# A change to a kernel

A Trainium2 kernel in raw Bass. Each change is traced through the code before it is run; then its result is given, and at the end why.

## The inputs

From the reference program:

~~~python
kernel_name = 'mk_early_fusion_d1_tok_img768_r4_b605f3'
~~~

The reference program's inputs, by name, type and shape:

~~~text
x: float32 [32, 3, 96, 96]
txt: float32 [32, 128, 192]
L0_tok_ln_gamma: float32 [3840]
L0_tok_ln_beta: float32 [3840]
L0_tok_W: float32 [192, 3840]
L0_tok_b: float32 [192]
L0_attn_w_key: float32 [512, 192]
L0_attn_w_value: float32 [512, 192]
L0_attn_w_query: float32 [512, 192]
L0_attn_w_gate: float32 [8, 192]
L0_attn_w_out: float32 [192, 512]
L0_ffn_norm_w: float32 [192]
L0_ffn_router_w: float32 [8, 192]
L0_ffn_gate_w: float32 [8, 384, 192]
L0_ffn_up_w: float32 [8, 384, 192]
L0_ffn_down_w: float32 [8, 192, 384]
~~~

## The kernel

This version passes the check below. Parts that the changes do not touch are left out, as marked.

~~~python
from contextlib import ExitStack
import concourse.bass as bass
from concourse import mybir
ALU = mybir.AluOpType
ACT = mybir.ActivationFunctionType
AX = mybir.AxisListType
F32 = mybir.dt.float32
F32R = mybir.dt.float32r
BF16 = mybir.dt.bfloat16
I32 = mybir.dt.int32
U32 = mybir.dt.uint32
P = 128
B = 32
D = 192
DH = 96
GRID = 6
NPATCH = GRID * GRID
CH = 3
PARTS = 5
PFEAT = 16 * 16 * PARTS * CH
SEQ = 164
TQ = 4
TILES = SEQ // TQ
PTILES = NPATCH // TQ
CHUNK = 16
CT_TILES = CHUNK // TQ
CHUNKS = -(-SEQ // CHUNK)
NH = 8
DK = 64
SPAD = CHUNKS * CHUNK
NE = 8
DE = 384
FC = DE // P
REGION = TILES * P + P
SLOTS = TILES * 2 + NE
TAB = SLOTS + 2
D1 = P
D2 = D - P
LN_EPS = 1e-5
RMS_EPS = 1e-6
DECAY = 0.95
WRITE = 0.1
C_KEY, C_TOK = 0, CHUNKS
C_MASK = C_TOK + TILES
C_STAT = C_MASK + CHUNK
C_EXP = C_STAT + 24
C_SLOT = C_EXP + NE
C_ALL = C_SLOT + TAB
class Steps:
    def __init__(self, eng, sem):
        self.eng, self.sem, self.base, self.n = eng, sem, 0, 0
    def mark(self, ins):
        self.n += 1
        return ins.then_inc(self.sem, 1)
    def wait(self):
        self.eng.wait_ge(self.sem, self.base + self.n)
    def wait_apart(self):
        self.wait()
        self.eng.nop(nofuse=True)
    def link(self, ins):
        self.mark(ins)
        self.wait()
    def enter(self, trip, per_trip):
        self.start, self.per = self.base + self.n, per_trip
        self.base, self.n = trip * per_trip + self.start, 0
    def leave(self, trips):
        assert self.n == self.per, (self.n, self.per)
        self.base, self.n = self.start + trips * self.per, 0
def build(nc, x, txt, gamma, beta, W, bias, w_key, w_value, w_query, w_gate, w_out,
          norm_w, router_w, gate_w, up_w, down_w, consts, out):
    with ExitStack() as ctx:
        ctx.enter_context(nc.allow_non_contiguous_dma("small transposed parameters"))
        base0 = nc.sbuf_base + (-nc.sbuf_base) % 64
        top = [base0]
        def at(name, shape, dt, offset):
            return nc.alloc_sbuf_tensor_at(name, shape, dt, offset=offset)
        def room(nbytes):
            a = top[0]
            top[0] = a + nbytes + (-nbytes) % 32
            assert top[0] <= nc.sbuf_usable_end, (name_of, top[0])
            return a
        name_of = "sbuf"
        def sb(name, shape, dt=F32):
            n = 4 if dt != BF16 else 2
            for s in shape[1:]:
                n *= s
            return at(name, shape, dt, room(n))
        def sem(name):
            return ctx.enter_context(nc.semaphore(name))
        r_img = room(CH * 64 * 64 * 4)
# ... lines 91 to 113 left out
        hres = at("hres", [P, TILES * D], F32, r_hres)
# ... lines 115 to 120 left out
        r_act = room(2 * 2 * SPAD * NH * 4)
# ... lines 122 to 124 left out
        strip = [at(f"strip{i}", [P, CH, 4, P], F32, r_act + 6144 + 6144 * i) for i in range(2)]
        raw_d1 = at("raw_d1", [D1, NE, DE], F32, r_tail)
        raw_d2 = at("raw_d2", [D2, NE, DE], F32, r_act)
        xs = [at(f"xs{i}", [P, 2 * P], F32, r_act + 12288 + 1024 * i) for i in range(2)]
        r_ffn = r_xt + NE * FC * D * 4
        xh = [at(f"xh{i}", [P, 2 * P], F32R, r_ffn + 1024 * i) for i in range(2)]
        xl = [at(f"xl{i}", [P, 2 * P], F32R, r_ffn + 2048 + 1024 * i) for i in range(2)]
        sg = [at(f"sg{i}", [P, DE], F32, r_ffn + 4096 + 1536 * i) for i in range(2)]
        hh = [at(f"hh{i}", [P, DE], F32, r_ffn + 7168 + 1536 * i) for i in range(2)]
        hth = [at(f"hth{i}", [P, DE], F32R, r_ffn + 10240 + 1536 * i) for i in range(2)]
        htl = [at(f"htl{i}", [P, DE], F32R, r_ffn + 13312 + 1536 * i) for i in range(2)]
        ysb = [at(f"ysb{i}", [P, D], F32, r_ffn + 16384 + 768 * i) for i in range(2)]
        yg = [[at(f"yg{i}_{k}", [P, D], F32, r_act + 768 * (2 * i + k)) for k in range(2)] for i in range(4)]
        ofin = [at(f"ofin{i}", [P, D], F32, r_act + 6144 + 768 * i) for i in range(4)]
        oacc = [at(f"oacc{i}", [P, D], F32, r_act + 9216 + 768 * i) for i in range(4)]
        cst = sb("cst", [P, C_ALL])
        ident = sb("ident", [P, P])
        ltri = sb("ltri", [P, P], BF16)
# ... lines 143 to 164 left out
        idxf = sb("idxf", [P, TILES * 2])
        rankf = sb("rankf", [P, TILES * 2])
        r_small = room(4 * 1024)
# ... lines 168 to 174 left out
        posu = [sb(f"posu{p}", [P, 8], U32) for p in range(2)]
        arow = sb("arow", [P, D])
        crow = sb("crow", [P, D])
        xf = [[at(f"xf{p}_{j}", [P, D], F32, r_img + 43008 + 768 * (4 * p + j)) for j in range(4)] for p in range(2)]
        h2 = [[at(f"h2_{p}_{j}", [P, D], F32, r_img + 20480 * p + 768 * j) for j in range(4)] for p in range(2)]
        kc = [at(f"kc{p}", [DH, 4, P], F32, r_img + 16384 + 2048 * p) for p in range(2)]
        x0 = [at(f"x0_{j}", [P, D], F32, r_img + 4096 + 768 * j) for j in range(2)]
        x0n = [at(f"x0n_{j}", [P, D], F32, r_img + 6144 + 768 * j) for j in range(2)]
        x0T = at("x0T", [DH, 2, SPAD], F32, r_img + 8192)
        zrow = at("zrow", [P, D], F32, r_small + 3072)
        tmp = [at(f"tmp{i}", [P, D], F32, r_small + 768 * i) for i in range(2)]
        top_small, top[0] = top[0], r_act + 14336
        tab = sb("tab", [P, 2, TAB], I32)
        slotf = sb("slotf", [P, 3, TAB])
        tabf = sb("tabf", [P, TAB, NE])
        ypj = at("ypj", [P, TILES * 2, NE], F32, top[0] - TAB * NE * 4)
        ct = sb("ct", [P, 8, NE])
        cti = sb("cti", [P, 2, NE], I32)
        wts = sb("wts", [P, TILES * 2])
        esum = sb("esum", [P, TILES])
        ypos = sb("ypos", [P, TILES * 2])
        yposu = sb("yposu", [P, TILES * 2], U32)
        assert top[0] <= r_act + 2 * 2 * SPAD * NH * 4
        top[0] = top_small
        ygi = [sb(f"ygi{i}", [P, 2], U32) for i in range(4)]
        disp = nc.dram_tensor("disp", [(NE + 1) * REGION, D], F32, kind="Internal").ap()
        ydram = nc.dram_tensor("ydram", [SLOTS * P, D], F32, kind="Internal").ap()
        bank = [ctx.enter_context(nc.psum_tensor(f"bank{i}", [P, 512], F32)) for i in range(8)]
        s_attw, s_wraw, s_gam, s_bet, s_cst, s_par = (sem(n) for n in (
            "attn_weights_in", "patch_weights_in", "gamma_in", "beta_in", "consts_in", "params_in"))
# ... lines 205 to 223 left out
        s_o, s_h2, s_nu, s_ns = sem("attn_mm"), sem("h2_ready"), sem("state_mm"), sem("state_ready")
# ... lines 225 to 230 left out
        s_xs = [sem(f"xs_in{i}") for i in range(2)]
        s_ys = [sem(f"y_stored{i}") for i in range(2)]
        s_xst, s_xh, s_xlo, s_gu, s_sg, s_hh = (sem(n) for n in (
            "xsT_mm", "xsT_high", "xsT_low", "gate_up_mm", "silu", "hidden"))
        s_ht, s_hth, s_htl, s_dn, s_y = (sem(n) for n in (
            "hiddenT_mm", "hiddenT_high", "hiddenT_low", "down_mm", "y_ready"))
        s_exp, s_w, s_yp = sem("softmax_exp"), sem("weights_ready"), sem("y_positions")
        s_ygi = sem("gather_index")
        s_yg = [sem(f"gathered{i}") for i in range(4)]
        s_fin = sem("final_ready")
        s_out = [sem(f"out_stored{i}") for i in range(4)]
        txt_q = txt.rearrange("b (n q) d -> q b n d", q=TQ)
        out_t = out.rearrange("b s d -> s b d")
        hres3 = hres.rearrange("p (n d) -> p n d", d=D)
        block = ctx.enter_context(nc.Block())
        def part_of(dr, s):
            return (1 if s == 0 else 3) if dr <= 0 else (4 if s == 0 else 2)
        wv5 = wraw[:].rearrange("p m (y x c) -> p m y x c", y=16, x=16)
        def pipeline(eng, step, parts, ahead):
            first, last = -max(ahead), SLOTS - 1 - min(ahead)
            lo = -min(ahead) + (-min(ahead)) % 2
            n = (SLOTS - max(ahead) - lo) // 2
            def there(k):
                return "".join(p for p, a in zip(parts, ahead) if 0 <= k + a < SLOTS)
            for k in range(first, lo):
                step(k, k % 2, there(k))
            with eng.Fori(0, n) as i:
                for b in range(2):
                    step(2 * i + (lo + b), b)
            for k in range(lo + 2 * n, last + 1):
                step(k, k % 2, there(k))
        def around(c):
            def tiles(k):
                return min(CT_TILES, TILES - CT_TILES * k) if 0 <= k < CHUNKS else 0
            return tuple(tiles(c + k) if isinstance(c, int) else CT_TILES for k in (-1, 1, 2))
        def experts_out(eng, side):
            done = s_eout[side]
            for n in range(32 + 12):
                eng.wait_ge(s_et, n + 1)
                b = bank[n % 4]
                if n < 32:
                    col, half, rows = DE * (n // 2), n % 2, (D1, D2)[n % 2]
                    src, nw = b[0:rows, 0:DE], nwab[0:rows, half:half + 1]
                    hi = (wb if half else wa_h)[0:rows, col:col + DE]
                    lo = wb[D2:P, col:col + DE] if half else wa_l[:, col:col + DE]
                    if side:
                        ins = nc.scalar.activation(hi, src, ACT.Copy, scale=nw)
                    else:
                        eng.wait_ge(s_eout[1], n + 1)
                        ins = nc.vector.scalar_tensor_tensor(out=lo, in0=src, scalar=nw, in1=hi.bitcast(F32),
                                                             op0=ALU.mult, op1=ALU.subtract)
                else:
                    col = 2 * D * (n - 32)
                    hi, lo = wd_h[:, col:col + 2 * D], wd_l[:, col:col + 2 * D]
                    if side:
                        ins = nc.scalar.copy(hi, b[:, 0:2 * D])
                    else:
                        eng.wait_ge(s_eout[1], n + 1)
                        ins = nc.vector.tensor_tensor(lo, b[:, 0:2 * D], hi.bitcast(F32), ALU.subtract)
                ins.then_inc(done, 1)
        @block.sync
        def _(sp):
            sp.dma_start(wraw[:], W.rearrange("(m p) f -> p m f", p=DH)).then_inc(s_wraw, 16)
            sp.dma_start(bet[:], beta.partition_broadcast(DH)).then_inc(s_bet, 16)
            sp.dma_start(gam[:], gamma.partition_broadcast(DH)).then_inc(s_gam, 16)
            for c in range(CH):
                for ih in range(2):
                    for jh in range(2):
                        q = 32 * (2 * ih + jh)
                        r0, c0 = 8 - 8 * ih, 8 - 8 * jh
                        sp.dma_start(img[q:q + 32, c, r0:r0 + 56, c0:c0 + 56],
                                     x[:, c, 40 * ih:40 * ih + 56, 40 * jh:40 * jh + 56]).then_inc(s_img, 16)
            sp.wait_ge(s_wprep, 1)
            for q in range(TQ):
                sp.dma_start(hres3[32 * q:32 * q + 32, PTILES:TILES, :], txt_q[q]).then_inc(s_txt, 16)
            sp.wait_ge(s_it, 32)
            sp.wait_ge(s_sq, 18)
            sp.dma_start(x0[0][:], txt[0]).then_inc(s_x0, 16)
            sp.wait_ge(s_ptok, PTILES)
            for q in range(TQ):
                sp.dma_start(x0[1][PTILES * q:PTILES * q + PTILES, :],
                             hres3[32 * q:32 * q + 1, 0:PTILES, :]).then_inc(s_x0, 16)
            sp.wait_ge(s_pat, PTILES)
            sp.dma_start(raw_g[:], gate_w.rearrange("e (c f) d -> f (e c) d", f=P)).then_inc(s_rawg, 16)
            sp.dma_start(raw_u[:], up_w.rearrange("e (c f) d -> f (e c) d", f=P)).then_inc(s_rawg, 16)
            sp.wait_ge(s_kc, CHUNKS)
            sp.dma_start(raw_d2[:], down_w[:, D1:D].rearrange("e p f -> p e f")).then_inc(s_rawd, 16)
            sp.wait_ge(s_lg, CHUNKS)
            sp.dma_start(raw_d1[:], down_w[:, 0:D1].rearrange("e p f -> p e f")).then_inc(s_rawd, 16)
            sp.wait_ge(s_tab, 1)
            for e in range(NE):
                n = sp.value_load(cti[0:1, 1, e:e + 1], min_val=0, max_val=TILES * P)
                sp.dma_start(disp[bass.ds(n + e * REGION, P), :], zrow[:]).then_inc(s_zf, 16)
            sp.dma_start(disp[NE * REGION:NE * REGION + P, :], zrow[:]).then_inc(s_zf, 16)
            sp.wait_ge(s_zf, 16 * (NE + 1))
            for p in range(2):
                for j in range(4):
                    n = len([c for c in range(p, CHUNKS, 2) if 4 * c + j < TILES])
                    sp.wait_ge(s_scat[p][j], 32 * n)
            def load_slot(s, b, first=False):
                if not first:
                    sp.wait_ge(s_xst, s - 1)
                row = sp.value_load(tab[0:1, 0, bass.ds(s, 1)], min_val=0, max_val=NE * REGION)
                sp.dma_start(xs[b][:, 0:D], disp[bass.ds(row, P), :]).then_inc(s_xs[b], 16)
                sp.dma_start(xs[b][:, D:2 * P], disp[bass.ds(row, P), D1:D]).then_inc(s_xs[b], 16)
            load_slot(0, 0, True)
            load_slot(1, 1, True)
            with sp.Fori(0, SLOTS // 2 - 1) as i:
                for b in range(2):
                    load_slot(2 * i + 2 + b, b)
            def store_out(n, j):
                sp.wait_ge(s_fin, n + 1)
                sp.dma_start(out_t[bass.ds(n * TQ, TQ)], ofin[j][:]).then_inc(s_out[j], 16)
            with sp.Fori(0, TILES // 4) as i:
                for j in range(4):
                    store_out(4 * i + j, j)
            store_out(TILES - 1, 0)
            for j in range(4):
                sp.wait_ge(s_out[j], 16 * len(range(j, TILES, 4)) + 16)
        @block.scalar
        def _(act):
            steps = Steps(act, s_act)
# ... lines 353 to 355 left out
            act.dma_start(woraw[:], w_out.rearrange("(m p) f -> p m f", p=DH)).then_inc(s_attw, 16)
            act.dma_start(cst[:], consts).then_inc(s_cst, 16)
            act.dma_start(biasc[:], bias.rearrange("(m p) -> p m", p=DH)).then_inc(s_par, 16)
            act.dma_start(nwc[:], norm_w.rearrange("(m p) -> p m", p=DH)).then_inc(s_par, 16)
            act.dma_start(nwab[:, 0:1], norm_w[0:D1].unsqueeze(1)).then_inc(s_par, 16)
            act.dma_start(nwab[0:D2, 1:2], norm_w[D1:D].unsqueeze(1)).then_inc(s_par, 16)
            for m in range(2):
                act.dma_start(wgT[:, m, :], w_gate[:, DH * m:DH * m + DH].rearrange("h p -> p h")).then_inc(s_par, 16)
# ... lines 364 to 407 left out
            def std1(c, nt):
                act.wait_ge(s_v1, c + 1)
                nc.scalar.activation(sc[:, 4:4 + nt], sc[:, 0:nt], ACT.Sqrt).then_inc(s_sd1, 1)
            def norm1(c, nt):
                act.wait_ge(s_r1, c + 1)
                for j in range(nt):
                    nc.scalar.activation(xn[j][:], hres[:, bass.ds((4 * c + j) * D, D)], ACT.Identity,
                                         scale=sc[:, 8 + j:9 + j], bias=sc[:, 12 + j:13 + j]).then_inc(s_xn, 1)
            def xT_out(c, par, nt):
                for k in range(-(-nt // 2)):
                    act.wait_ge(s_t, 2 * c + k + 1)
                    w = P * min(2, nt - 2 * k)
                    nc.scalar.copy(xT[par][:, :, 256 * k:256 * k + w],
                                   bank[1 + k][0:DH, :].rearrange("p (m s) -> p m s", m=2)[:, :, 0:w]).then_inc(s_xT, 1)
            def xfT_out(c, nt):
                for k in range(-(-nt // 2)):
                    act.wait_ge(s_t2, 2 * c + k + 1)
                    w = P * min(2, nt - 2 * k)
                    nc.scalar.copy(xfT[:, :, 256 * k:256 * k + w],
                                   bank[1 + k][0:DH, :].rearrange("p (m s) -> p m s", m=2)[:, :, 0:w]).then_inc(s_xfT, 1)
            def std2(c):
                act.wait_ge(s_v2, c + 1)
                nc.scalar.activation(sd2[:, 8:16], sd2[:, 0:8], ACT.Sqrt).then_inc(s_sd2, 1)
            def norm2(c, par, uses, nt):
                act.wait_ge(s_s2, c + 1)
                for j in range(nt):
                    if uses is not None:
                        act.wait_ge(s_scat[par][j], 32 * uses)
                    nc.scalar.activation(xf[par][j][:], h2[par][j][:], ACT.Identity,
                                         scale=sd2[:, 24 + j:25 + j], bias=sd2[:, 28 + j:29 + j]).then_inc(s_xf, 1)
            def keys(c, par, first=False):
                if not first:
                    act.wait_ge(s_rt, c - 1)
                for k, t in enumerate((keysT, valsT)):
                    ins = nc.scalar.copy(kc[par][:, 2 * k:2 * k + 2, :],
                                         t[:].rearrange("p m c s -> p m (c s)")[:, :, bass.ds(c * P, P)])
                ins.then_inc(s_kc, 1)
            def rows(c):
                act.wait_ge(s_rt, c + 1)
                nc.scalar.activation(crow[:], bank[7][:, D:2 * D], ACT.Copy, scale=kgate[:, bass.ds(c, 1)]).then_inc(s_cr, 1)
                nc.scalar.copy(arow[:], bank[7][:, 0:D]).then_inc(s_ar, 1)
# ... lines 449 to 482 left out
            experts_out(act, 1)
            act.wait_ge(s_w, 1)
            nc.scalar.activation(top8[:], top8[:], ACT.Exp).then_inc(s_exp, 1)
            def step(k, b, parts="xsht"):
                if "x" in parts:
                    act.wait_ge(s_xst, k + 3)
                    nc.scalar.copy(xh[b][:], bank[5][:, 0:2 * P]).then_inc(s_xh, 1)
                if "s" in parts:
                    act.wait_ge(s_gu, k + 2)
                    nc.scalar.activation(sg[1 - b][:], bank[2 * (1 - b)][:, 0:DE], ACT.Silu).then_inc(s_sg, 1)
                if "h" in parts:
                    act.wait_ge(s_ht, k + 1)
                    nc.scalar.copy(hth[b][:], bank[4][:, 0:DE]).then_inc(s_hth, 1)
                if "t" in parts:
                    act.wait_ge(s_y, k - 1)
                    act.dma_start(ydram[bass.ds((k - 2) * P, P), :], ysb[b][:]).then_inc(s_ys[b], 16)
            pipeline(act, step, "xsht", (2, 1, 0, -2))
        @block.gpsimd
        def _(pool):
            pool.memset(ident[:], 0.0).then_inc(s_pool, 1)
            pool.memset(onesb[:], 1.0).then_inc(s_pool, 1)
            pool.memset(ltri[:], 1.0).then_inc(s_pool, 1)
            pool.wait_ge(s_pool, 3)
            pool.affine_select(out=ident[:], in_=ident[:], compare_op=ALU.not_equal, fill=1.0, base=0,
                               pattern=[[-1, P]], channel_multiplier=1)
            pool.affine_select(out=ltri[:], in_=ltri[:], compare_op=ALU.is_gt, fill=0.0, base=0,
                               pattern=[[1, P]], channel_multiplier=-1).then_inc(s_cons, 1)
            pool.wait_ge(s_img, 16 * 12)
            pool.wait_ge(s_border, 1)
            for r in range(8):
                if r >= 2:
                    pool.wait_ge(s_it, 4 * (r - 1))
                for c in range(CH):
                    ins = pool.tensor_copy(strip[r % 2][:, c].rearrange("p m (y x) -> p m y x", y=8),
                                           img[:, c, 8 * r:8 * r + 8, :].rearrange("p y (m x) -> p m y x", m=4))
                ins.then_inc(s_strip, 1)
            def scatter(c, par, nt):
                pool.wait_ge(s_pos, c + 1)
                for j in range(nt):
                    pool.wait_ge(s_xf, 4 * c + j + 1)
                    pool.nop(nofuse=True)
                    for k in range(2):
                        pool.indirect_dma_start(disp, bass.IndirectOffsetOnAxis(
                            ap=posu[par][:, 2 * j + k:2 * j + k + 1], axis=0), xf[par][j][:], None
                            ).then_inc(s_scat[par][j], 16)
            with pool.Fori(0, 4) as i:
                scatter(2 * i, 0, 4)
                scatter(2 * i + 1, 1, 4)
            scatter(8, 0, 4)
            scatter(9, 1, 4)
            scatter(10, 0, 1)
            for b in range(2):
                pool.wait_ge(s_ys[b], 16 * SLOTS // 2 + 16)
            def gather(n, j, reuse):
                pool.wait_ge(s_ygi, n + 1)
                if reuse is not None:
                    pool.wait_ge(s_fin, reuse)
                pool.nop(nofuse=True)
                for k in range(2):
                    pool.indirect_dma_start(yg[j][k][:], None, ydram, bass.IndirectOffsetOnAxis(
                        ap=ygi[j][:, k:k + 1], axis=0)).then_inc(s_yg[j], 16)
            for j in range(4):
                gather(j, j, None)
            with pool.Fori(1, TILES // 4) as i:
                for j in range(4):
                    gather(4 * i + j, j, 4 * i + j - 3)
            gather(TILES - 1, 0, TILES - 4)
        @block.tensor
        def _(pe):
            pe.wait_ge(s_cons, 1)
# ... lines 553 to 653 left out
            def ranks(c, nt):
                pe.wait_ge(s_e, c + 1)
                w = 8 * nt
                pe.matmul(bank[3][:, 64:64 + w], ltri[:], eb[:, 0:nt, :], start=True, stop=False)
                pe.matmul(bank[3][:, 64:64 + w], onesb[:], ecum[:, 0:nt, :], start=False, stop=True).then_inc(s_pf, 1)
            def attend(c, par, tiles):
                for j in tiles:
                    o = bank[5 + j // 2][:, D * (j % 2):D * (j % 2) + D]
                    for m in range(2):
                        pe.matmul(o, xT[par][:, m, P * j:P * j + P], nst[:, m, :], start=(m == 0), stop=False)
                    pe.matmul(o, sm[:, P * j:P * j + P], crow[:], start=False, stop=True).then_inc(s_o, 1)
# ... lines 665 to 717 left out
            for n in range(44):
                if n >= 4:
                    pe.wait_ge(s_eout[0], n - 3)
                if n == 24:
                    for p in range(2):
                        for j in range(4):
                            pe.wait_ge(s_scat[p][j], 32 * len([c for c in range(p, CHUNKS, 2) if 4 * c + j < TILES]))
                b = bank[n % 4]
                if n < 32:
# ... lines 727 to 745 left out
            def step(k, b, parts="xght"):
                if "x" in parts:
                    pe.wait_ge(s_xs[b], 16 * (k - b + 4))
                    if not isinstance(k, int) or k >= -1:
                        pe.wait_ge(s_xlo, k + 2)
                    for m in range(2):
                        ins = pe.transpose(bank[5][:, P * m:P * m + P], xs[b][:, P * m:P * m + P], ident[:])
                    ins.then_inc(s_xst, 1)
                if "g" in parts:
                    o = 1 - b
                    e = pe.snap(gate_reg[o], min_val=0, max_val=NE - 1)
                    pe.wait_ge(s_xlo, k + 2)
                    for which in range(2):
                        cols = bass.ds(e * (2 * DE) + DE * which, DE)
                        acc = bank[2 * o + which][:, 0:DE]
                        pe.matmul(acc, xh[o][:, 0:P], wa_h[:, cols], start=True, stop=False)
                        pe.matmul(acc, xh[o][:, 0:P], wa_l[:, cols], start=False, stop=False)
                        pe.matmul(acc, xl[o][:, 0:P], wa_h[:, cols], start=False, stop=False)
                        pe.matmul(acc, xh[o][:, P:2 * P], wb[:, cols], start=False, stop=False)
                        ins = pe.matmul(acc, xl[o][0:D2, P:2 * P], wb[0:D2, cols], start=False, stop=True)
                    ins.then_inc(s_gu, 1)
                if "h" in parts:
                    pe.wait_ge(s_hh, k + 1)
                    if not isinstance(k, int) or k >= 1:
                        pe.wait_ge(s_htl, k)
                    for c in range(FC):
                        ins = pe.transpose(bank[4][:, P * c:P * c + P], hh[b][:, P * c:P * c + P], ident[:])
                    ins.then_inc(s_ht, 1)
                if "t" in parts:
                    o = 1 - b
                    e = pe.snap(down_reg[o], min_val=0, max_val=NE - 1)
                    pe.wait_ge(s_htl, k)
                    for c in range(FC):
                        cols = bass.ds(e * (FC * D) + c * D, D)
                        acc = bank[6 + o][:, 0:D]
                        pe.matmul(acc, hth[o][:, P * c:P * c + P], wd_h[:, cols], start=(c == 0), stop=False)
                        pe.matmul(acc, hth[o][:, P * c:P * c + P], wd_l[:, cols], start=False, stop=False)
                        ins = pe.matmul(acc, htl[o][:, P * c:P * c + P], wd_h[:, cols], start=False, stop=(c == FC - 1))
                    ins.then_inc(s_dn, 1)
                if "g" in parts:
                    pe.reg_mov(down_reg[1 - b], gate_reg[1 - b])
                    if not isinstance(k, int) or k + 3 < TAB:
                        pe.reg_load(gate_reg[1 - b], tab[0:1, 1, bass.ds(k + 3, 1)])
            pipeline(pe, step, "xght", (2, 1, 0, -1))
        @block.vector
        def _(v):
            st = Steps(v, s_dve)
            for k in s_ys + s_out:
                v.sem_inc(k, 16)
            for ih in range(2):
                v.memset(img[64 * ih:64 * ih + 64, :, 56 * ih:56 * ih + 8, :], 0.0)
# ... lines 797 to 835 left out
            def img_out(g):
                v.wait_ge(s_it, g + 1)
                v.tensor_copy(imgT[:, g // 4, g % 4, :, :],
                              bank[3 + g % 2][:, 0:CH * P].rearrange("p (c t) -> p c t", c=CH)).then_inc(s_itout, 1)
# ... lines 840 to 873 left out
            v.wait_ge(s_x0, 16 * 5)
            v.memset(x0T[:, :, SEQ:SPAD], 0.0)
            rows = (P, NPATCH)
            st.mark(v.memset(zrow[:], 0.0))
            st.mark(v.memset(sd2[:], 1.0))
            for k in range(2):
                st.mark(v.bn_stats(stats[0:rows[k], k, :], x0[k][0:rows[k], :]))
            st.wait()
            for k in range(2):
                st.mark(v.bn_aggr(mv[0:rows[k], k, :], stats[0:rows[k], k, :]))
            st.wait()
            for k in range(2):
                ins = v.tensor_scalar(sd2[0:rows[k], 16 + k:17 + k], mv[0:rows[k], k, 1:2], LN_EPS, None, ALU.add)
# ... lines 887 to 922 left out
            def ln1_add(c, nt):
                v.wait_ge(s_r1, c + 1)
                for j in range(nt):
                    t = hres[:, bass.ds((4 * c + j) * D, D)]
                    v.wait_ge(s_xn, 4 * c + j + 1)
                    st.mark(v.tensor_scalar(t, t, sc[:, 16 + j:17 + j], sc[:, 12 + j:13 + j], ALU.mult, ALU.add))
            def attend(c, nt, first=False):
                w = P * nt
                v.wait_ge(s_sc, c + 1)
                v.tensor_tensor(sm[:, 0:w].rearrange("p (t b) -> p t b", b=B),
                                bank[0][:, 0:w].rearrange("p (t b) -> p t b", b=B),
                                cst[:, C_MASK:C_MASK + TQ * nt].unsqueeze(2).to_broadcast([P, TQ * nt, B]),
                                ALU.mult).then_inc(s_sm, 1)
# ... lines 936 to 956 left out
            def places(c, par, nt, wait_e=None):
                v.wait_ge(s_pf, c + 1)
                v.wait_ge(s_e, c + 1)
                st.mark(v.tensor_copy(ecum[:, 0, :], ecum[:, 4, :]))
                fi = idxf[:, bass.ds(c * 8, 2 * nt)]
                rk = rankf[:, bass.ds(c * 8, 2 * nt)]
                st.link(v.tensor_tensor(ohm[:, 0:16 * nt].rearrange("p (j k e) -> p j k e", k=2, e=NE),
                                        oh[:, 0:16 * nt].rearrange("p (j k e) -> p j k e", k=2, e=NE),
# ... lines 965 to 967 left out
                st.link(v.scalar_tensor_tensor(out=posf[:, 0:2 * nt], in0=fi, scalar=float(REGION), in1=rk,
                                               op0=ALU.mult, op1=ALU.add))
                v.tensor_copy(posu[par][:, 0:2 * nt], posf[:, 0:2 * nt]).then_inc(s_pos, 1)
            def residual(c, par, nt):
                for j in range(nt):
                    v.wait_ge(s_o, 4 * c + min(j // 2 * 2 + 2, nt))
                    v.scalar_tensor_tensor(out=h2[par][j][:], in0=bank[5 + j // 2][:, D * (j % 2):D * (j % 2) + D],
                                           scalar=cst[:, bass.ds(4 * c + (j + C_TOK), 1)],
                                           in1=hres[:, bass.ds((4 * c + j) * D, D)], op0=ALU.mult, op1=ALU.add
                                           ).then_inc(s_h2, 1)
            def state(c):
                v.wait_ge(s_nu, c + 1)
                v.tensor_tensor(nst[:], nst[:], bank[4][0:DH, 0:384].rearrange("p (m d) -> p m d", m=2),
                                ALU.add).then_inc(s_ns, 1)
# ... lines 982 to 1066 left out
            st.mark(v.tensor_copy(tab[:, 0, :], slotf[:, 1, :]))
            v.tensor_copy(tab[:, 1, :], slotf[:, 0, :]).then_inc(s_tab, 1)
            st.wait()
            t3 = top8[:].rearrange("p (n e) -> p n e", e=8)
            st.link(v.tensor_copy(esum[:], t3[:, :, 0]))
            v.tensor_tensor(t3, t3, esum[:].unsqueeze(2).to_broadcast([P, TILES, 8]), ALU.subtract).then_inc(s_w, 1)
            for k in range(1):
                st.link(v.tensor_tensor(ypj[:], cst[:, C_EXP:C_EXP + NE].unsqueeze(1).to_broadcast([P, 2 * TILES, NE]),
                                        idxf[:].unsqueeze(2).to_broadcast([P, 2 * TILES, NE]), ALU.is_equal))
                st.link(v.tensor_tensor(ypj[:], ypj[:], fst.unsqueeze(1).to_broadcast([P, 2 * TILES, NE]), ALU.mult))
                st.link(v.tensor_reduce(ypos[:], ypj[:], AX.X, ALU.add))
                st.link(v.scalar_tensor_tensor(out=ypos[:], in0=ypos[:], scalar=float(P), in1=rankf[:],
                                               op0=ALU.mult, op1=ALU.add))
                st.link(v.tensor_copy(yposu[:], ypos[:]))
            experts_out(v, 0)
            v.wait_ge(s_exp, 1)
            st.link(v.tensor_reduce(esum[:], t3, AX.X, ALU.add))
            st.link(v.reciprocal(esum[:], esum[:]))
            st.link(v.tensor_tensor(wts[:].rearrange("p (n k) -> p n k", k=2), t3[:, :, 0:2],
                                    esum[:].unsqueeze(2).to_broadcast([P, TILES, 2]), ALU.mult))
            def step(k, b, parts="xght"):
                if "x" in parts:
                    v.wait_ge(s_xh, k + 3)
                    v.tensor_tensor(xl[b][:], bank[5][:, 0:2 * P], xh[b][:].bitcast(F32), ALU.subtract).then_inc(s_xlo, 1)
                if "g" in parts:
                    o = 1 - b
                    v.wait_ge(s_sg, k + 2)
                    v.tensor_tensor(hh[o][:], sg[o][:], bank[2 * o + 1][:, 0:DE], ALU.mult).then_inc(s_hh, 1)
                if "h" in parts:
                    v.wait_ge(s_hth, k + 1)
                    v.tensor_tensor(htl[b][:], bank[4][:, 0:DE], hth[b][:].bitcast(F32), ALU.subtract).then_inc(s_htl, 1)
                if "t" in parts:
                    o = 1 - b
                    v.wait_ge(s_dn, k)
                    v.wait_ge(s_ys[o], 8 * (k - 1 - o) + 16)
                    v.tensor_copy(ysb[o][:], bank[6 + o][:, 0:D]).then_inc(s_y, 1)
            pipeline(v, step, "xght", (2, 1, 0, -1))
            def index(n, j):
                v.tensor_copy(ygi[j][:], yposu[:, bass.ds(2 * n, 2)]).then_inc(s_ygi, 1)
            def combine(n, j, k, stored):
                v.wait_ge(s_yg[j], 32 * k)
                v.scalar_tensor_tensor(out=oacc[j][:], in0=yg[j][0][:], scalar=wts[:, bass.ds(2 * n, 1)],
                                       in1=hres[:, bass.ds(n * D, D)], op0=ALU.mult, op1=ALU.add).then_inc(s_h2, 1)
                v.wait_ge(s_h2, TILES + 1 + n)
                if stored is not None:
                    v.wait_ge(s_out[j], stored)
                v.scalar_tensor_tensor(out=ofin[j][:], in0=yg[j][1][:], scalar=wts[:, bass.ds(2 * n + 1, 1)],
                                       in1=oacc[j][:], op0=ALU.mult, op1=ALU.add).then_inc(s_fin, 1)
            for j in range(4):
                index(j, j)
            with v.Fori(0, TILES // 4 - 1) as i:
                for j in range(4):
                    combine(4 * i + j, j, i + 1, 16 * i + 16)
                    index(4 * i + 4 + j, j)
            for j in range(4):
                combine(TILES - 5 + j, j, TILES // 4, 16 * (TILES // 4))
                if j == 0:
                    index(TILES - 1, 0)
            combine(TILES - 1, 0, TILES // 4 + 1, 16 * (TILES // 4) + 16)
STEPS_PER_CHUNK = 52
_INS = ['x', 'txt', 'L0_tok_ln_gamma', 'L0_tok_ln_beta', 'L0_tok_W', 'L0_tok_b', 'L0_attn_w_key', 'L0_attn_w_value',
        'L0_attn_w_query', 'L0_attn_w_gate', 'L0_attn_w_out', 'L0_ffn_norm_w', 'L0_ffn_router_w', 'L0_ffn_gate_w',
        'L0_ffn_up_w', 'L0_ffn_down_w']
def shape_constants():
# ... lines 1131 to 1133 left out
    step = p % CHUNK
# ... lines 1135 to 1143 left out
        c[:, C_STAT + k] = 1.0 + inner
    c[:, C_EXP:C_EXP + NE] = np.arange(NE)
    c[:, C_SLOT:C_SLOT + TAB] = np.arange(TAB)
    return c.astype(np.float32)
def kernel(**inputs):
    import numpy as np
    import concourse.bacc as bacc
    from concourse.bass_utils import run_bass_kernel_spmd
    nc = bacc.Bacc("TRN2", target_bir_lowering=False, num_devices=1)
    arrays, args = {}, []
    for name in _INS:
        a = np.ascontiguousarray(inputs[name])
        arrays[f"in_{name}"] = a
        args.append(nc.dram_tensor(f"in_{name}", a.shape, mybir.dt.from_np(a.dtype), kind="ExternalInput").ap())
    arrays["in_consts"] = shape_constants()
    args.append(nc.dram_tensor("in_consts", (P, C_ALL), F32, kind="ExternalInput").ap())
    args.append(nc.dram_tensor("out_0", (B, SEQ, D), F32, kind="ExternalOutput").ap())
    build(nc, *args)
    r = run_bass_kernel_spmd(nc, [arrays], core_ids=[0])
    return r.results[0]["out_0"]
~~~

## The check

Each version is built for the chip and then run in the instruction-level simulator with its race detector on. The run must end, and the outputs must be finite and agree with the reference within bounds. A version can fail by a data race, a semaphore race, a deadlock, NaN or inf, wrong values, a read of memory that it has not written, or a refusal by the build. The simulator fills memory that was never written with NaN and refuses most reads of bytes that still belong to an earlier tile. The race detector takes semaphore waits and drains, with what follows from them, as order. Queue order serves between TensorE's matmuls and transposes, except in the row-tile case below; on another engine it does not order a compute instruction's write after an earlier compute instruction's read, whatever the distance. It also counts as data races, when nothing orders them, two engines on one PSUM bank and 32-partition quadrant, reads included; two matmuls from different row tiles of one tiling mode into one bank and quadrant; and two Pool instructions in which different Q7 cores both read or both write the same 16 partitions, the cores being counted from each operand's start partition. A wait on an engine's compute instruction covers its earlier compute instructions. Most reads of SBUF or PSUM bytes last written under another tensor's name are refused, padding included.

## Change 1, to the kernel above

~~~diff
--- before.py
+++ after.py
@@ -45,7 +45,12 @@
 C_STAT = C_MASK + CHUNK
 C_EXP = C_STAT + 24
 C_SLOT = C_EXP + NE
-C_ALL = C_SLOT + TAB
+C_DEST = C_SLOT + TAB
+C_PAD = C_DEST + TILES
+C_ALL = C_PAD + 1
+DROW = D + 2
+TOKENS = B * SEQ
+GROUP = 4
 class Steps:
     def __init__(self, eng, sem):
         self.eng, self.sem, self.base, self.n = eng, sem, 0, 0
@@ -125,7 +130,7 @@
         strip = [at(f"strip{i}", [P, CH, 4, P], F32, r_act + 6144 + 6144 * i) for i in range(2)]
         raw_d1 = at("raw_d1", [D1, NE, DE], F32, r_tail)
         raw_d2 = at("raw_d2", [D2, NE, DE], F32, r_act)
-        xs = [at(f"xs{i}", [P, 2 * P], F32, r_act + 12288 + 1024 * i) for i in range(2)]
+        dest = at("dest", [P, SLOTS], U32, r_act + 12288)
         r_ffn = r_xt + NE * FC * D * 4
         xh = [at(f"xh{i}", [P, 2 * P], F32R, r_ffn + 1024 * i) for i in range(2)]
         xl = [at(f"xl{i}", [P, 2 * P], F32R, r_ffn + 2048 + 1024 * i) for i in range(2)]
@@ -134,9 +139,7 @@
         hth = [at(f"hth{i}", [P, DE], F32R, r_ffn + 10240 + 1536 * i) for i in range(2)]
         htl = [at(f"htl{i}", [P, DE], F32R, r_ffn + 13312 + 1536 * i) for i in range(2)]
         ysb = [at(f"ysb{i}", [P, D], F32, r_ffn + 16384 + 768 * i) for i in range(2)]
-        yg = [[at(f"yg{i}_{k}", [P, D], F32, r_act + 768 * (2 * i + k)) for k in range(2)] for i in range(4)]
-        ofin = [at(f"ofin{i}", [P, D], F32, r_act + 6144 + 768 * i) for i in range(4)]
-        oacc = [at(f"oacc{i}", [P, D], F32, r_act + 9216 + 768 * i) for i in range(4)]
+        yall = at("yall", [P, TILES * 2 * D], F32, r_img)
         cst = sb("cst", [P, C_ALL])
         ident = sb("ident", [P, P])
         ltri = sb("ltri", [P, P], BF16)
@@ -175,30 +178,30 @@
         posu = [sb(f"posu{p}", [P, 8], U32) for p in range(2)]
         arow = sb("arow", [P, D])
         crow = sb("crow", [P, D])
-        xf = [[at(f"xf{p}_{j}", [P, D], F32, r_img + 43008 + 768 * (4 * p + j)) for j in range(4)] for p in range(2)]
+        xfd = [at(f"xf{p}", [P, CT_TILES, DROW], F32, r_img + CH * 64 * 64 * 4 - (2 - p) * CT_TILES * DROW * 4)
+               for p in range(2)]
+        xf = [[xfd[p][:, j, 0:D] for j in range(CT_TILES)] for p in range(2)]
         h2 = [[at(f"h2_{p}_{j}", [P, D], F32, r_img + 20480 * p + 768 * j) for j in range(4)] for p in range(2)]
         kc = [at(f"kc{p}", [DH, 4, P], F32, r_img + 16384 + 2048 * p) for p in range(2)]
         x0 = [at(f"x0_{j}", [P, D], F32, r_img + 4096 + 768 * j) for j in range(2)]
         x0n = [at(f"x0n_{j}", [P, D], F32, r_img + 6144 + 768 * j) for j in range(2)]
         x0T = at("x0T", [DH, 2, SPAD], F32, r_img + 8192)
-        zrow = at("zrow", [P, D], F32, r_small + 3072)
+        zrow = at("zrow", [P, DROW], F32, r_small + 3072)
         tmp = [at(f"tmp{i}", [P, D], F32, r_small + 768 * i) for i in range(2)]
         top_small, top[0] = top[0], r_act + 14336
         tab = sb("tab", [P, 2, TAB], I32)
         slotf = sb("slotf", [P, 3, TAB])
         tabf = sb("tabf", [P, TAB, NE])
-        ypj = at("ypj", [P, TILES * 2, NE], F32, top[0] - TAB * NE * 4)
         ct = sb("ct", [P, 8, NE])
         cti = sb("cti", [P, 2, NE], I32)
         wts = sb("wts", [P, TILES * 2])
         esum = sb("esum", [P, TILES])
-        ypos = sb("ypos", [P, TILES * 2])
-        yposu = sb("yposu", [P, TILES * 2], U32)
         assert top[0] <= r_act + 2 * 2 * SPAD * NH * 4
         top[0] = top_small
-        ygi = [sb(f"ygi{i}", [P, 2], U32) for i in range(4)]
-        disp = nc.dram_tensor("disp", [(NE + 1) * REGION, D], F32, kind="Internal").ap()
-        ydram = nc.dram_tensor("ydram", [SLOTS * P, D], F32, kind="Internal").ap()
+        dnow = [at(f"dnow{i}", [P, 1], U32, r_act + 13760 + 32 * i) for i in range(2)]
+        xs = [sb("xs0", [P, 2 * P + 2]), at("xs1", [P, 2 * P + 2], F32, r_act + 12704)]
+        disp = nc.dram_tensor("disp", [(NE + 1) * REGION, DROW], F32, kind="Internal").ap()
+        ydram = nc.dram_tensor("ydram", [2 * TOKENS + 2 * P, D], F32, kind="Internal").ap()
         bank = [ctx.enter_context(nc.psum_tensor(f"bank{i}", [P, 512], F32)) for i in range(8)]
         s_attw, s_wraw, s_gam, s_bet, s_cst, s_par = (sem(n) for n in (
             "attn_weights_in", "patch_weights_in", "gamma_in", "beta_in", "consts_in", "params_in"))
@@ -234,11 +237,10 @@
             "xsT_mm", "xsT_high", "xsT_low", "gate_up_mm", "silu", "hidden"))
         s_ht, s_hth, s_htl, s_dn, s_y = (sem(n) for n in (
             "hiddenT_mm", "hiddenT_high", "hiddenT_low", "down_mm", "y_ready"))
-        s_exp, s_w, s_yp = sem("softmax_exp"), sem("weights_ready"), sem("y_positions")
-        s_ygi = sem("gather_index")
-        s_yg = [sem(f"gathered{i}") for i in range(4)]
-        s_fin = sem("final_ready")
-        s_out = [sem(f"out_stored{i}") for i in range(4)]
+        s_exp, s_w, s_dest, s_dnow = (sem(n) for n in (
+            "softmax_exp", "weights_ready", "result_rows", "result_rows_copied"))
+        s_yg = [sem(f"results_in{i}") for i in range(-(-TILES // GROUP))]
+        s_fin, s_out = sem("final_ready"), sem("out_stored")
         txt_q = txt.rearrange("b (n q) d -> q b n d", q=TQ)
         out_t = out.rearrange("b s d -> s b d")
         hres3 = hres.rearrange("p (n d) -> p n d", d=D)
@@ -246,9 +248,9 @@
         def part_of(dr, s):
             return (1 if s == 0 else 3) if dr <= 0 else (4 if s == 0 else 2)
         wv5 = wraw[:].rearrange("p m (y x c) -> p m y x c", y=16, x=16)
-        def pipeline(eng, step, parts, ahead):
+        def pipeline(eng, step, parts, ahead, peel=0):
             first, last = -max(ahead), SLOTS - 1 - min(ahead)
-            lo = -min(ahead) + (-min(ahead)) % 2
+            lo = -min(ahead) + (-min(ahead)) % 2 + peel
             n = (SLOTS - max(ahead) - lo) // 2
             def there(k):
                 return "".join(p for p, a in zip(parts, ahead) if 0 <= k + a < SLOTS)
@@ -288,6 +290,11 @@
                         eng.wait_ge(s_eout[1], n + 1)
                         ins = nc.vector.tensor_tensor(lo, b[:, 0:2 * D], hi.bitcast(F32), ALU.subtract)
                 ins.then_inc(done, 1)
+        def load_results(eng, t):
+            n = min(GROUP, TILES - t)
+            eng.dma_start(yall[:, 2 * D * t:2 * D * (t + n)].rearrange("p (n w) -> p n w", n=n),
+                          ydram[2 * P * t:2 * P * (t + n), :].rearrange("(n p k) d -> p n (k d)", p=P, k=2)
+                          ).then_inc(s_yg[t // GROUP], 16)
         @block.sync
         def _(sp):
             sp.dma_start(wraw[:], W.rearrange("(m p) f -> p m f", p=DH)).then_inc(s_wraw, 16)
@@ -330,23 +337,23 @@
             def load_slot(s, b, first=False):
                 if not first:
                     sp.wait_ge(s_xst, s - 1)
+                    sp.wait_ge(s_dest, s - 1)
                 row = sp.value_load(tab[0:1, 0, bass.ds(s, 1)], min_val=0, max_val=NE * REGION)
-                sp.dma_start(xs[b][:, 0:D], disp[bass.ds(row, P), :]).then_inc(s_xs[b], 16)
-                sp.dma_start(xs[b][:, D:2 * P], disp[bass.ds(row, P), D1:D]).then_inc(s_xs[b], 16)
+                sp.dma_start(xs[b][:, 0:D], disp[bass.ds(row, P), 0:D]).then_inc(s_xs[b], 16)
+                sp.dma_start(xs[b][:, D:2 * P + 2], disp[bass.ds(row, P), D1:DROW]).then_inc(s_xs[b], 16)
             load_slot(0, 0, True)
             load_slot(1, 1, True)
             with sp.Fori(0, SLOTS // 2 - 1) as i:
                 for b in range(2):
                     load_slot(2 * i + 2 + b, b)
-            def store_out(n, j):
+            for b in range(2):
+                sp.wait_ge(s_ys[b], 16 * SLOTS // 2)
+            for g in range(0, TILES, 2 * GROUP):
+                load_results(sp, g)
+            with sp.Fori(0, TILES) as n:
                 sp.wait_ge(s_fin, n + 1)
-                sp.dma_start(out_t[bass.ds(n * TQ, TQ)], ofin[j][:]).then_inc(s_out[j], 16)
-            with sp.Fori(0, TILES // 4) as i:
-                for j in range(4):
-                    store_out(4 * i + j, j)
-            store_out(TILES - 1, 0)
-            for j in range(4):
-                sp.wait_ge(s_out[j], 16 * len(range(j, TILES, 4)) + 16)
+                sp.dma_start(out_t[bass.ds(n * TQ, TQ)], hres[:, bass.ds(n * D, D)]).then_inc(s_out, 16)
+            sp.wait_ge(s_out, 16 * TILES)
         @block.scalar
         def _(act):
             steps = Steps(act, s_act)
@@ -483,7 +490,7 @@
             experts_out(act, 1)
             act.wait_ge(s_w, 1)
             nc.scalar.activation(top8[:], top8[:], ACT.Exp).then_inc(s_exp, 1)
-            def step(k, b, parts="xsht"):
+            def step(k, b, parts="xsh"):
                 if "x" in parts:
                     act.wait_ge(s_xst, k + 3)
                     nc.scalar.copy(xh[b][:], bank[5][:, 0:2 * P]).then_inc(s_xh, 1)
@@ -493,10 +500,11 @@
                 if "h" in parts:
                     act.wait_ge(s_ht, k + 1)
                     nc.scalar.copy(hth[b][:], bank[4][:, 0:DE]).then_inc(s_hth, 1)
-                if "t" in parts:
-                    act.wait_ge(s_y, k - 1)
-                    act.dma_start(ydram[bass.ds((k - 2) * P, P), :], ysb[b][:]).then_inc(s_ys[b], 16)
-            pipeline(act, step, "xsht", (2, 1, 0, -2))
+            pipeline(act, step, "xsh", (2, 1, 0))
+            for b in range(2):
+                act.wait_ge(s_ys[b], 16 * SLOTS // 2)
+            for g in range(GROUP, TILES, 2 * GROUP):
+                load_results(act, g)
         @block.gpsimd
         def _(pool):
             pool.memset(ident[:], 0.0).then_inc(s_pool, 1)
@@ -523,7 +531,7 @@
                     pool.nop(nofuse=True)
                     for k in range(2):
                         pool.indirect_dma_start(disp, bass.IndirectOffsetOnAxis(
-                            ap=posu[par][:, 2 * j + k:2 * j + k + 1], axis=0), xf[par][j][:], None
+                            ap=posu[par][:, 2 * j + k:2 * j + k + 1], axis=0), xfd[par][:, j, :], None
                             ).then_inc(s_scat[par][j], 16)
             with pool.Fori(0, 4) as i:
                 scatter(2 * i, 0, 4)
@@ -531,22 +539,16 @@
             scatter(8, 0, 4)
             scatter(9, 1, 4)
             scatter(10, 0, 1)
-            for b in range(2):
-                pool.wait_ge(s_ys[b], 16 * SLOTS // 2 + 16)
-            def gather(n, j, reuse):
-                pool.wait_ge(s_ygi, n + 1)
-                if reuse is not None:
-                    pool.wait_ge(s_fin, reuse)
+            def store(k, b):
+                pool.wait_ge(s_y, k + 1)
+                pool.tensor_copy(dnow[b][:], dest[:, bass.ds(k, 1)]).then_inc(s_dnow, 1)
+                pool.wait_ge(s_dnow, k + 1)
                 pool.nop(nofuse=True)
-                for k in range(2):
-                    pool.indirect_dma_start(yg[j][k][:], None, ydram, bass.IndirectOffsetOnAxis(
-                        ap=ygi[j][:, k:k + 1], axis=0)).then_inc(s_yg[j], 16)
-            for j in range(4):
-                gather(j, j, None)
-            with pool.Fori(1, TILES // 4) as i:
-                for j in range(4):
-                    gather(4 * i + j, j, 4 * i + j - 3)
-            gather(TILES - 1, 0, TILES - 4)
+                pool.indirect_dma_start(ydram, bass.IndirectOffsetOnAxis(ap=dnow[b][:], axis=0),
+                                        ysb[b][:], None).then_inc(s_ys[b], 16)
+            with pool.Fori(0, SLOTS // 2) as i:
+                for b in range(2):
+                    store(2 * i + b, b)
         @block.tensor
         def _(pe):
             pe.wait_ge(s_cons, 1)
@@ -718,7 +720,7 @@
             for n in range(44):
                 if n >= 4:
                     pe.wait_ge(s_eout[0], n - 3)
-                if n == 24:
+                if n == 20:
                     for p in range(2):
                         for j in range(4):
                             pe.wait_ge(s_scat[p][j], 32 * len([c for c in range(p, CHUNKS, 2) if 4 * c + j < TILES]))
@@ -790,7 +792,7 @@
         @block.vector
         def _(v):
             st = Steps(v, s_dve)
-            for k in s_ys + s_out:
+            for k in []:
                 v.sem_inc(k, 16)
             for ih in range(2):
                 v.memset(img[64 * ih:64 * ih + 64, :, 56 * ih:56 * ih + 8, :], 0.0)
@@ -874,7 +876,8 @@
             v.wait_ge(s_x0, 16 * 5)
             v.memset(x0T[:, :, SEQ:SPAD], 0.0)
             rows = (P, NPATCH)
-            st.mark(v.memset(zrow[:], 0.0))
+            st.link(v.memset(zrow[:], 0.0))
+            st.mark(v.tensor_copy(zrow[:, D:D + 1], cst[:, C_PAD:C_PAD + 1]))
             st.mark(v.memset(sd2[:], 1.0))
             for k in range(2):
                 st.mark(v.bn_stats(stats[0:rows[k], k, :], x0[k][0:rows[k], :]))
@@ -958,6 +961,9 @@
                 v.wait_ge(s_pf, c + 1)
                 v.wait_ge(s_e, c + 1)
                 st.mark(v.tensor_copy(ecum[:, 0, :], ecum[:, 4, :]))
+                st.mark(v.tensor_copy(xfd[par][:, 0:nt, D], cst[:, bass.ds(4 * c + C_DEST, nt)]))
+                st.mark(v.tensor_copy(xfd[par][:, 0:nt, D + 1],
+                                      idxf[:, bass.ds(c * 8, 2 * nt)].rearrange("p (j k) -> p j k", k=2)[:, :, 0]))
                 fi = idxf[:, bass.ds(c * 8, 2 * nt)]
                 rk = rankf[:, bass.ds(c * 8, 2 * nt)]
                 st.link(v.tensor_tensor(ohm[:, 0:16 * nt].rearrange("p (j k e) -> p j k e", k=2, e=NE),
@@ -1070,14 +1076,6 @@
             t3 = top8[:].rearrange("p (n e) -> p n e", e=8)
             st.link(v.tensor_copy(esum[:], t3[:, :, 0]))
             v.tensor_tensor(t3, t3, esum[:].unsqueeze(2).to_broadcast([P, TILES, 8]), ALU.subtract).then_inc(s_w, 1)
-            for k in range(1):
-                st.link(v.tensor_tensor(ypj[:], cst[:, C_EXP:C_EXP + NE].unsqueeze(1).to_broadcast([P, 2 * TILES, NE]),
-                                        idxf[:].unsqueeze(2).to_broadcast([P, 2 * TILES, NE]), ALU.is_equal))
-                st.link(v.tensor_tensor(ypj[:], ypj[:], fst.unsqueeze(1).to_broadcast([P, 2 * TILES, NE]), ALU.mult))
-                st.link(v.tensor_reduce(ypos[:], ypj[:], AX.X, ALU.add))
-                st.link(v.scalar_tensor_tensor(out=ypos[:], in0=ypos[:], scalar=float(P), in1=rankf[:],
-                                               op0=ALU.mult, op1=ALU.add))
-                st.link(v.tensor_copy(yposu[:], ypos[:]))
             experts_out(v, 0)
             v.wait_ge(s_exp, 1)
             st.link(v.tensor_reduce(esum[:], t3, AX.X, ALU.add))
@@ -1086,6 +1084,10 @@
                                     esum[:].unsqueeze(2).to_broadcast([P, TILES, 2]), ALU.mult))
             def step(k, b, parts="xght"):
                 if "x" in parts:
+                    v.wait_ge(s_xst, k + 3)
+                    v.scalar_tensor_tensor(out=dest[:, bass.ds(k + 2, 1)], in0=xs[b][:, 2 * P + 1:2 * P + 2],
+                                           scalar=slotf[:, 0, bass.ds(k + 2, 1)], in1=xs[b][:, 2 * P:2 * P + 1],
+                                           op0=ALU.not_equal, op1=ALU.add).then_inc(s_dest, 1)
                     v.wait_ge(s_xh, k + 3)
                     v.tensor_tensor(xl[b][:], bank[5][:, 0:2 * P], xh[b][:].bitcast(F32), ALU.subtract).then_inc(s_xlo, 1)
                 if "g" in parts:
@@ -1098,32 +1100,26 @@
                 if "t" in parts:
                     o = 1 - b
                     v.wait_ge(s_dn, k)
-                    v.wait_ge(s_ys[o], 8 * (k - 1 - o) + 16)
+                    if not isinstance(k, int) or k > 2:
+                        v.wait_ge(s_ys[o], 8 * (k - 1 - o))
                     v.tensor_copy(ysb[o][:], bank[6 + o][:, 0:D]).then_inc(s_y, 1)
-            pipeline(v, step, "xght", (2, 1, 0, -1))
-            def index(n, j):
-                v.tensor_copy(ygi[j][:], yposu[:, bass.ds(2 * n, 2)]).then_inc(s_ygi, 1)
-            def combine(n, j, k, stored):
-                v.wait_ge(s_yg[j], 32 * k)
-                v.scalar_tensor_tensor(out=oacc[j][:], in0=yg[j][0][:], scalar=wts[:, bass.ds(2 * n, 1)],
-                                       in1=hres[:, bass.ds(n * D, D)], op0=ALU.mult, op1=ALU.add).then_inc(s_h2, 1)
-                v.wait_ge(s_h2, TILES + 1 + n)
-                if stored is not None:
-                    v.wait_ge(s_out[j], stored)
-                v.scalar_tensor_tensor(out=ofin[j][:], in0=yg[j][1][:], scalar=wts[:, bass.ds(2 * n + 1, 1)],
-                                       in1=oacc[j][:], op0=ALU.mult, op1=ALU.add).then_inc(s_fin, 1)
-            for j in range(4):
-                index(j, j)
-            with v.Fori(0, TILES // 4 - 1) as i:
-                for j in range(4):
-                    combine(4 * i + j, j, i + 1, 16 * i + 16)
-                    index(4 * i + 4 + j, j)
-            for j in range(4):
-                combine(TILES - 5 + j, j, TILES // 4, 16 * (TILES // 4))
-                if j == 0:
-                    index(TILES - 1, 0)
-            combine(TILES - 1, 0, TILES // 4 + 1, 16 * (TILES // 4) + 16)
-STEPS_PER_CHUNK = 52
+            pipeline(v, step, "xght", (2, 1, 0, -1), peel=2)
+            for n in range(TILES):
+                if n % GROUP == 0:
+                    v.wait_ge(s_yg[n // GROUP], 16)
+                if n % 2 == 0:
+                    pair = range(n, min(n + 2, TILES))
+                    for k in range(2):
+                        for a in pair:
+                            t, y = hres[:, D * a:D * (a + 1)], yall[:, 2 * D * a + D * k:2 * D * a + D * k + D]
+                            ins = v.scalar_tensor_tensor(out=t, in0=y, scalar=wts[:, 2 * a + k:2 * a + k + 1], in1=t,
+                                                         op0=ALU.mult, op1=ALU.add)
+                            if k:
+                                ins.then_inc(s_fin, 1)
+                            else:
+                                st.mark(ins)
+                        st.wait()
+STEPS_PER_CHUNK = 54
 _INS = ['x', 'txt', 'L0_tok_ln_gamma', 'L0_tok_ln_beta', 'L0_tok_W', 'L0_tok_b', 'L0_attn_w_key', 'L0_attn_w_value',
         'L0_attn_w_query', 'L0_attn_w_gate', 'L0_attn_w_out', 'L0_ffn_norm_w', 'L0_ffn_router_w', 'L0_ffn_gate_w',
         'L0_ffn_up_w', 'L0_ffn_down_w']
@@ -1144,6 +1140,8 @@
         c[:, C_STAT + k] = 1.0 + inner
     c[:, C_EXP:C_EXP + NE] = np.arange(NE)
     c[:, C_SLOT:C_SLOT + TAB] = np.arange(TAB)
+    c[:, C_DEST:C_DEST + TILES] = 2 * (P * np.arange(TILES)[None] + p[:, None])
+    c[:, C_PAD] = 2 * (TOKENS + p)
     return c.astype(np.float32)
 def kernel(**inputs):
     import numpy as np
~~~

### Trace

1. Hunks in order.
- Constants: `C_DEST`, `C_PAD` widen `cst`; `DROW`=194, `TOKENS`=5248, `GROUP`=4.
- `dest` [128,90] U32 at `r_act`+12288 replaces the old `xs`.
- `yg`, `ofin`, `oacc` removed; `yall` at `r_img`.
- `xfd[p]` [128,4,194] at the end of the image region; `xf` becomes views; `zrow` 194 wide; `ypj`, `ypos`, `yposu`, `ygi` removed; `dnow`, new `xs` (258 columns); `disp` 194 wide; `ydram` 10752 rows.
- Semaphores: `s_dest`, `s_dnow`, 11 `s_yg`, one `s_out`.
- `pipeline` gains `peel`.
- `load_results` added.
- SP: `s_dest` wait, wider loads, result loads, stores from `hres`.
- ScalarE: part "t" removed, result loads added.
- Pool: scatter from `xfd[par][:, j, :]`; gathers replaced by `store`.
- TensorE: `s_scat` waits at n=20.
- VectorE: no pre-increments; `zrow` column D; two copies into `xfd` in `places`; `ypos` block removed; `dest` write; new `s_ys` wait; new combine; `STEPS_PER_CHUNK` 54.
- Host: `C_DEST`, `C_PAD` columns.

2. Layout. The image region is 49152 bytes. Each `xfd` takes 4·194·4=3104 bytes: `xfd[0]` at 42944..46048, `xfd[1]` at 46048..49152. `h2[1]` ends at 20480+3072, clear of both. From `r_act`: `dest` 12288..12648, `xs1` 12704..13736 (1032 bytes), `dnow` 13760 and 13792, `tab` from 14336. `raw_d2` covers 0..12288. `zrow` 3072..3848 fits in the 4096 of `r_small`. None of these overlap. `yall` is 41·2·192·4=62976 bytes, 13824 past the image region. What follows it, and `r_xt`, are defined in lines left out. The move from n==24 to n==20 guards some weight write against `xfd` starting 64 bytes lower; those destinations are also left out. SBUF grows by about 1056 (`xs0`) plus 168 (`cst`) minus 128 (`ygi`); the total cannot be formed.

3. New writes in `places(c, par, nt)`. The copies into `xfd[par][:, 0:nt, D]` and `D+1` write bytes that the scatter now reads, since its source is `xfd[par][:, j, :]`. Read-after-write: `scatter` waits `s_pos` ≥ c+1. That count comes from the `posu` copy at the end of `places`, and a wait on an engine's compute instruction covers its earlier compute instructions. Closed.

4. Write-after-read: is the write for chunk c ordered after the scatter of chunk c−2, same `par`, same bytes? Take c=2, par=0. Scatter(0) issues two DMAs per j, and `s_scat[0][j]` reaches 32 when both finish. The Trainium skill, "DMA: Bandwidth & Descriptors", states that only the full completion increment says a DMA has finished. The printed waits inside `places` are `s_pf` ≥ 3 and `s_e` ≥ 3. Neither is `s_scat`. The only in-loop wait on `s_scat` is ScalarE's in `norm2`: `act.wait_ge(s_scat[par][j], 32 * uses)`, one j at a time, before it writes `xf[par][j]`. VectorE inherits that order only if `places(2)` follows `norm2(2)` for all four j.

5. Test of that chain. `places(c)` needs `idxf`, the chosen experts of chunk c, and waits `s_pf` from TensorE's `ranks(c)`, which waits `s_e` ≥ c+1. The experts come from router logits. `xfT_out(c)` waits `s_t2` and copies transposes into `xfT`. If those transposes read `xf[par][j]`, they wait `s_xf` for each tile, and the chain runs: `s_scat` → `norm2(c)` → transposes → `xfT` → logits → picks → `s_e` → `places(c)`. `norm2` writes `xf` only through `s_xf`, and the name `xfT` points that way, but `turn`, `logits` and `picks` are left out. The passing code gives a second constraint: `places(c)` already rewrote `posu[par]`, which scatter(c−2) reads as its offsets, with no printed `s_scat` wait on VectorE. Since that passed the race detector, the `posu` copy in `places(c)` was ordered after all DMAs of scatter(c−2). The VectorE waits available are those at or before the head of `places`, plus own-engine links and three unprinted lines. The new copies stand after the head waits, so they inherit the same order unless the wait sits in lines 965 to 967, which by position are rank arithmetic. Largely closed. First write of `xfd[0]` bytes 42944..43008 over image data: chunk 0 follows the patch work through `hres`.

6. Step count. `places` gains two marks: 52+2=54 agrees, given one call per chunk.

7. Values. `zrow` column 192 is 2(5248+p), column 193 is 0. The second load puts `disp` columns 128..194 into `xs` 192..258, so column 256 is the destination and 257 the first expert. `dest` = (first ≠ slot expert) + base. A token gets row 2(128n+p)+k, matching `(n p k) d` and `wts[:, 2a+k]`. Padding rows give 10496+2p+{0,1}, at most 10751, inside 10752, unique within one DMA. The F32 to U32 conversion is the same kind as the `posu` copy.

8. Padding rows across DMAs. Different slots write the same padding rows of `ydram`. Store k and store k−2 share `s_ys[b]` and are ordered: VectorE's copy for slot k waits for it, and Pool waits `s_y` ≥ k+1. Store k−1 uses the other semaphore. Slot k=1: `s_y` ≥ 2 comes from step k=2 on VectorE, where the `s_ys` wait is skipped. Nothing orders store 1 after store 0's completion. In general the copy for slot s waits `s_ys[s%2]` only, covering s−2, s−4; the earlier copy for s−1 covers s−3. Store s and s−1 are unordered.

9. Do adjacent slots hit the same rows? SLOTS=90; the tokens give 10496 assignments = 82 full slots, with at most 8 partial ones. An expert's last slot has padding at partitions p ≥ count mod 128. Slots beyond the used ones load the zero block at `NE*REGION`, all 128 rows padding. Used slots number the sum of ceil(count/128), at most 89 unless... each expert wastes under one slot, so used ≤ 89, typically about 86. With about four trailing empty slots, two adjacent ones both write rows 10496+2p+bit, with bit = (0 ≠ `slotf[:,0,s]`). Adjacent empty slots with equal or both non-zero expert values write identical rows, and expert 7's partial last slot shares rows with the first empty slot when its value is non-zero. These are two unordered DMA writes to the same DRAM bytes. The old code gave each slot its own rows `(k-2)*P`. Whether the detector tracks indirect destinations by actual row or by whole tensor, the Trainium skill does not say; the passing `disp` scatters are unordered with disjoint rows, so whole-tensor tracking is excluded, and per-row tracking would flag this overlap.

10. Remaining counts. VectorE `lo`=2+2=4, n=42; peeled k=−2..3 are ints. At k=3, o=0: waits `s_ys[0]` ≥ 16 (slot 0). At k=4, o=1: 16. At k=90, o=1: 704=44 stores. Correct. `dnow[b]` rewrite at k follows `s_y` ≥ k+1, hence store k−2. `dest` column k precedes `s_y` k+1 on VectorE. `xs` reload of slot s waits `s_dest` ≥ s−1, the read of slot s−2. `v.wait_ge(s_xst, k+3)` carries the load through TensorE. Final waits are 720=45·16. `s_yg` groups: SP 0,2,..,10; ScalarE 1,..,9. `s_out` ends at 656, waited once at the full count. No cycle appears.

11. Weighing. The `xfd` writes appear closed by the order `posu` already needed. The unordered stores of adjacent slots into shared padding rows of `ydram` stand on printed lines and occur for almost any routing. The forecast is a data race on `ydram`; a pass is possible if indirect writes are not compared by row.

Verdict before the run: it fails with a data race (chance of passing: 36 in 100).

### Result

The version failed with a data race.

~~~text
RaceCondition: Single-core race (core 0)
WRITE(ydram) without proper synchronization with prior op WRITE(ydram) that updates y_stored0 to 704, but this WRITE only waited on y_stored0 >= 688. Both are SDMA packets (numbered per (queue, engine) ring, over the whole run, in the order their producers registered them): prior is packet #168 on SWDGE queue 0 (qPoolDynamic) engine 11; current is packet #169 on SWDGE queue 0 (qPoolDynamic) engine 0: different SDMA engines of one queue, and nothing but a waited semaphore orders packets across engines. Remedy: wait the earlier DMA's semaphore before issuing the later one, or keep every packet o [cut]
Prior Instruction I-1354 :  PL DMACopy out=[dt.float32@ydram_set:[[192, 10752], [1, 192]]] in=[dt.float32@ysb0_95_set:[[192, 128], [1, 192]], dt.uint32@dnow0_166_set:[[1, 128], [1, 1]], R[Pool_last_index_1352]] queue=qPoolDynamic mode=Copy oob_is_err=True cce_op=AluOpType.bypass single_packet=False ant_dge_precooked=False  update:S[y_stored0]+=16
Current Instruction I-1367 :  PL DMACopy out=[dt.float32@ydram_set:[[192, 10752], [1, 192]]] in=[dt.float32@ysb1_96_set:[[192, 128], [1, 192]], dt.uint32@dnow1_167_set:[[1, 128], [1, 1]], R[Pool_last_index_1365]] queue=qPoolDynamic mode=Copy oob_is_err=True cce_op=AluOpType.bypass single_packet=False ant_dge_precooked=False  update:S[y_stored1]+=16
~~~

## Trying a fix

Steps 8 and 9 found this fault. Prior I-1354 stores slot 86 and takes `y_stored0` to 704, the 44th even store. Current I-1367 stores slot 87 from `ysb1`, ordered only behind 688, slot 84. Both write padding rows of `ydram`. `store` needs an order behind the preceding store.

~~~diff
--- before.py
+++ after.py
@@ -541,4 +541,5 @@
             scatter(10, 0, 1)
             def store(k, b):
+                pool.wait_ge(s_ys[1 - b], 8 * (k + b))
                 pool.wait_ge(s_y, k + 1)
                 pool.tensor_copy(dnow[b][:], dest[:, bass.ds(k, 1)]).then_inc(s_dnow, 1)
~~~

Store 2i now waits for 16i on `s_ys[1]`, and store 2i+1 for 16i+16 on `s_ys[0]`: each time the full count of the preceding store. Store 0 waits for zero, and no store waits for a later one, so no cycle arises. Space and increments are unchanged. The remaining risk is the part not yet run: the result loads into `yall`, which reaches 13824 bytes past the image region, and the combine. Their printed waits and counts agree, so a pass is likely. Chance of passing: 85 in 100.

The patched version passed the check.

The run confirms that waiting for the preceding store removes the race, and that the result loads and the combine pass as printed; the patched version was not run on a chip. The wait cures the fault but orders more than needed: every store waits for its neighbour, also where their rows are disjoint, so two stores never overlap. Separate padding rows for even and odd slots, with `ydram` enlarged to hold them, would keep that overlap. `C_PAD` alone cannot give them, since empty slots of both parities load the same zero block at `NE*REGION`; the slot's parity would have to enter where `dest` is formed.

## Why change 1 failed

The rule is in the message for packets on different SDMA engines and, in general, in the Trainium skill, "DMA: Bandwidth & Descriptors": sharing a queue or an issuing engine does not order the writes of two DMAs; a wait for the earlier one's full completion semaphore before the later is issued does.

Before the change each slot was stored to its own rows, `(k - 2) * P`, so unordered neighbours never met. The wait before VectorE's copy into `ysb` protects the reuse of that buffer: it puts store s behind store s−2, and the copy before it behind store s−3, but never behind store s−1.

On a chip (not run) the output would be unharmed: `load_results` reads only rows below 2·128·41 = 10496.

The trace in hindsight. Steps 8 and 9 decided it, and they hold. The failing run speaks for the detector comparing indirect writes by row, the doubt of steps 9 and 11: earlier neighbouring stores into `ydram` were just as unordered, and the first report came at slot 87. Step 5 rested on left-out lines (`turn`, `logits`, `picks`) and on the `posu` order; the patched version passes with no wait added for `xfd`, so an order exists, though its path is not confirmed from printed lines. Step 2 left `yall`'s overrun and the n==20 move open; the patched version passes with both as they were. Step 9's "about four trailing empty slots" was an estimate. Step 2's 168 bytes for `cst` leave out the rounding in `room`: 768 bytes become 960, a growth of 192, which does not touch the verdict.

To carry over. When fixed per-slot stores become an indirect scatter from two alternating buffers, work out the rows that padding entries address, and check that any two stores either write disjoint rows, dummy rows included, or that the later is issued in order behind the earlier one's completion, for example by a wait for its full count.
